# A change to a kernel

A Trainium2 kernel in raw Bass. Each change is traced through the code before it is run; then its result is given, and at the end why.

## The inputs

From the reference program:

~~~python
kernel_name = 'mk_seq_postln_d2_jaxref_r4_9bc4da'
~~~

The reference program's inputs, by name, type and shape:

~~~text
L0_attn_data: float32 [4, 1024, 1024]
L0_attn_weight: float32 [1024, 1024]
L0_attn_mask: int32 [1024, 1024]
L0_ffn_weight: float32 [1024, 1024]
L0_ffn_bias: float32 [1024]
L0_ffn_lora_A: float32 [3, 16, 1024]
L0_ffn_lora_B: float32 [3, 1024, 16]
L0_ffn_lora_start_indices: int32 [4]
L1_attn_Win: float32 [128, 1024]
L1_attn_bin: float32 [128]
L1_attn_ln1_w: float32 [4, 128]
L1_attn_ln1_b: float32 [4, 128]
L1_attn_phz_re: float32 [4, 128]
L1_attn_phz_im: float32 [4, 128]
L1_attn_lc_re: float32 [4, 128]
L1_attn_lc_im: float32 [4, 128]
L1_attn_sc_lin: float32 [4, 128]
L1_attn_ln2_w: float32 [4, 128]
L1_attn_ln2_b: float32 [4, 128]
L1_attn_W1: float32 [4, 512, 128]
L1_attn_b1: float32 [4, 512]
L1_attn_W2: float32 [4, 128, 512]
L1_attn_b2: float32 [4, 128]
L1_attn_lnl_w: float32 [128]
L1_attn_lnl_b: float32 [128]
L1_attn_Wout: float32 [1024, 128]
L1_attn_bout: float32 [1024]
L1_ffn_W: float32 [1024, 1024]
L1_ffn_b: float32 [1024]
L1_ffn_A: float32 [8, 16, 1024]
L1_ffn_B: float32 [8, 1024, 16]
L1_ffn_router_W: float32 [8, 1024]
L1_ffn_router_b: float32 [8]
~~~

## The kernel

This version passes the check below. Parts that the changes do not touch are left out, as marked.

~~~python
from contextlib import ExitStack
import concourse.bass as bass
from concourse import mybir
P = 128
D = 1024
KC = D // P
HALF = 512
BATCHES = 4
SEQ = 1024
TILES = BATCHES * SEQ // P
TPB = SEQ // P
TOKENS = BATCHES * SEQ
# ... lines 13 to 15 left out
UNITS = BATCHES * SEQ // HALF
# ... lines 17 to 20 left out
PARTS = 2 * KC
# ... lines 22 to 27 stand in the diff
I32 = mybir.dt.int32
ALU = mybir.AluOpType
ACT = mybir.ActivationFunctionType
AX = mybir.AxisListType.X
A_END, B_END, D_END = TILES, 2 * TILES, 3 * TILES
NB = D // 32
# ... lines 34 to 37 left out
def at_least(eng, semaphore, count):
    if count > 0:
        eng.wait_ge(semaphore, count)
# ... lines 41 to 46 left out
def mm_full(s):
    return mm_count(s, 1)
# ... lines 49 to 61 left out
def diagonals(n):
    return sum(part_place(i)[3] for i in range(n + 1))
# ... lines 64 to 71 left out
def part_bank(n):
    return 4 if n < BATCHES * PARTS or n % 2 == 0 else 7
# ... lines 74 to 91 left out
def build(nc, a, out):
# ... lines 93 to 100 left out
    X = CONST + 2880
    Y = X + 65536
    Z = Y + 65536
    R = Z + 28672
    W = R + 30720
    LAST = W + 15360
    used = [CONST]
    def at(name, offset, shape, dt=F32, align=32):
        return nc.alloc_sbuf_tensor_at(name, shape, dt, offset=offset, align_bytes=align)
    def small(name, shape, dt=F32):
        size = 4
        for n in shape[1:]:
            size *= n
        t = at(name, used[0], shape, dt, 16)
        used[0] += (size + 15) // 16 * 16
        assert used[0] <= X
        return t
    one = small("one", [P, 1])
    lnl_less = small("lnl_less", [P, 1])
    ident = small("ident", [P, P])
# ... lines 121 to 127 left out
    coef = small("coef", [P, 2 * BATCHES])
# ... lines 129 to 138 left out
    stats = small("stats", [P, 2, 2, 6])
# ... lines 140 to 145 left out
    c_stats = small("c_stats", [P, 2, 2, 6])
# ... lines 147 to 149 left out
    c_rstd = small("c_rstd", [P, 2])
# ... lines 151 to 160 stand in the diff
    rstd1, rstd2 = small("rstd1", [P, 2, 4]), small("rstd2", [P, 4])
# ... lines 162 to 192 left out
    row = at("row", Z + 20480, [P, 2, D])
# ... lines 194 to 206 left out
    b_in = at("b_in", R + 26624, [P, D])
# ... lines 208 to 211 left out
    wout_lo = at("wout_lo", R + 16384, [P, D], F32R)
    bias_rows = at("bias_rows", R, [P, D])
    cz = at("cz", R + 24576, [P, 2, 2, P], F32R)
    a_in = at("a_in", W, [P, 2, P])
    a_hi = at("a_hi", W + 1024, [P, 2, P], F32R)
    a_lo = at("a_lo", W + 2048, [P, 2, P], F32R)
# ... lines 218 to 223 stand in the diff
    block_on = at("block_on", W + 8192, [P, KC, NB])
    same_block = at("same_block", W + 9216, [P, P])
    centre = at("centre", W + 9728, [P, P])
    x = at("x", W, [P, HALF])
    z1 = at("z1", W + 3072, [P, HALF])
    squares1 = at("squares1", W + 5120, [P, HALF])
# ... lines 230 to 235 left out
    with ExitStack() as ctx:
        ps = ctx.enter_context(nc.psum_tensor("ps", [P, 8, HALF], F32))
        ps_x = ps[:, 2:4].rearrange("p b c -> p (b c)")
        ps_y = ps[:, 5:7].rearrange("p b c -> p (b c)")
        ps_h = ps[:, 7, 0:2 * P]
        ps_q, ps_l, ps_c = ps[:, 7, 0:KC], ps[0:1, 7, KC:KC + EXPERTS], ps[:, 7, 16:17]
# ... lines 242 to 248 stand in the diff
        small_loaded, win_loaded = sem("small_loaded"), sem("win_loaded")
        summed, spread, on_ready, masked = sem("summed"), sem("spread"), sem("on_ready"), sem("masked")
        diag_ready, w0_hi_ready, w0_lo_ready = sem("diag_ready"), sem("w0_hi_ready"), sem("w0_lo_ready")
        win_ready, win_hi_ready, win_lo_ready = sem("win_ready"), sem("win_hi_ready"), sem("win_lo_ready")
        centre_ready, bias_done, dve_done = sem("centre_ready"), sem("bias_done"), sem("dve_done")
# ... lines 254 to 260 stand in the diff
        a_loaded = [sem(f"a_loaded{i}") for i in range(2)]
# ... lines 262 to 268 stand in the diff
        h_stored = [sem(f"h_stored{i}") for i in range(2)]
# ... lines 270 to 289 left out
        zf_hi_ready, zf_lo_ready = sem("zf_hi_ready"), sem("zf_lo_ready")
# ... lines 291 to 297 stand in the diff
        totalled = [sem(f"totalled{i}") for i in range(2)]
        q_done, q_taken, l_done = sem("q_done"), sem("q_taken"), sem("l_done")
        shifted, exp_done, wide_ready = sem("shifted"), sem("exp_done"), sem("wide_ready")
        turned, coef_ready = sem("turned"), sem("coef_ready")
# ... lines 302 to 308 left out
            return (x_hi_third, x_lo_third) if s == 2 else (x_hi[:, x_slot(s)], x_lo[:, x_slot(s)])
# ... lines 310 to 315 stand in the diff
        def dense_out(s):
# ... lines 317 to 338 left out
        def _(sp):
# ... lines 340 to 342 left out
            def load_x(s):
                if s >= D_END:
                    return
                if s > B_END or A_END < s < B_END:
                    sp.wait_ge(x_turned, s - A_END)
# ... lines 348 to 361 left out
                else:
# ... lines 363 to 373 stand in the diff
                if n % PARTS < 4 and w_slot(n) >= 2:
                    sp.wait_ge(q_done, b - BATCHES + 1)
                if last >= 0 and not (w_slot(n) >= 2 and last < BATCHES * PARTS):
                    sp.wait_ge(w_hi_ready, last + 1)
# ... lines 378 to 384 stand in the diff
                if batch > 0:
# ... lines 386 to 389 left out
                sp.dma_start(b_in[:], a["expert_bt"]).then_inc(b_loaded, 16)
            def load_c(c):
# ... lines 392 to 395 left out
                if c == 0:
                    sp.wait_ge(mm_done, mm_full(B_END - 1))
                if c >= TPB + 3:
                    sp.wait_ge(c_stored[slot], 16 * c_uses(last))
# ... lines 400 to 406 stand in the diff
                if c >= TILES:
# ... lines 408 to 410 left out
                if c >= TPB + 2:
                    sp.wait_ge(c_mm, 2 * c - 2)
# ... lines 413 to 420 left out
            def store_z(m):
                sp.wait_ge(zf_hi_ready, m + 1)
                sp.wait_ge(zf_lo_ready, m + 1)
                for i, t in enumerate(zf_place(m)):
# ... lines 425 to 428 left out
                    sp.dma_start(x_first[:, k], a["x_t"][k]).then_inc(first_loaded[k], 16)
# ... lines 430 to 436 stand in the diff
            sp.dma_start(rw[:], a["router_w"]).then_inc(small_loaded, 16)
            sp.dma_start(rb[:], a["router_b"].partition_broadcast(1)).then_inc(small_loaded, 16)
            for s in range(2, A_END):
                load_x(s + 2)
# ... lines 441 to 447 stand in the diff
                b, j = batch_of(s), s % TPB
# ... lines 449 to 453 left out
                if b + 1 == BATCHES and j == 0:
                    sp.wait_ge(mm_done, mm_full(s - 1))
# ... lines 456 to 466 left out
            sp.dma_start(bias_rows[:], a["bout"].partition_broadcast(P)).then_inc(bout_loaded, 16)
            sp.dma_start(bias3[:], a["bias3"].partition_broadcast(P)).then_inc(bias3_loaded, 16)
# ... lines 469 to 524 left out
        def _(pe):
# ... lines 526 to 540 left out
            def terms(s, half, k, wall):
                bank, cols = ps[:, out_bank(s, half)], slice(half * HALF, (half + 1) * HALF)
# ... lines 543 to 546 left out
            def turn_x(s):
# ... lines 548 to 550 left out
                if s == A_END:
                    pe.wait_ge(evac_act, 2 * (A_END - 2) + 2)
# ... lines 553 to 558 left out
            def bank_free(s, half):
# ... lines 560 to 563 left out
                elif s == B_END + 1:
                    pe.wait_ge(c_added, 2 * (TPB + 2))
                elif s == B_END:
                    pe.wait_ge(z1_ready, LAST_END)
                else:
                    last = s - 2 if s == B_END + 2 else s - 1
                    pe.wait_ge(evac_dve, mm_count(last, half) - 2 * A_END)
            def product(s, half, chunks=range(KC)):
                if chunks[0] == 0:
                    if half == 0:
                        pe.wait_ge(hi_ready, s + 1)
                        pe.wait_ge(lo_ready, s + 1)
                    bank_free(s, half)
                wall = wall_x if s < A_END else walls[batch_of(s)]
                for k in chunks:
                    if s >= A_END and s % TPB == 0:
                        n = PARTS * batch_of(s) + 2 * k + half
                        pe.wait_ge(w_hi_ready, n + 1)
                        low_parts(pe, n)
                    last = terms(s, half, k, wall)
                if chunks[-1] == KC - 1:
                    last.then_inc(mm_done, 1)
            def weight_part(n):
# ... lines 587 to 604 stand in the diff
                if i == 0:
# ... lines 606 to 614 left out
            def turn_y(s):
# ... lines 616 to 619 left out
                for k in range(KC):
                    last = pe.transpose(ps_y[:, k * P:(k + 1) * P], row[:, s % 2, k * P:(k + 1) * P], ident[:])
                last.then_inc(y_turned, 1)
            def project_pair(pair):
                pe.wait_ge(y_hi_ready, 2 * pair + 2)
                pe.wait_ge(y_lo_ready, 2 * pair + 2)
                at_least(pe, h_evacuated, pair)
                if pair == 0:
                    pe.wait_ge(win_lo_ready, 1)
                for k in range(KC):
                    pe.matmul(ps_h, win_hi[:, k], y_hi[:, k], start=(k == 0), stop=False)
# ... lines 631 to 633 left out
            def first_biases():
                pe.wait_ge(small_loaded, 7 * 16)
                pe.wait_ge(centre_ready, 1)
                pe.matmul(ps[:, 6, 0:LAYERS + 1], centre[:], bias_in[:], start=True, stop=True).then_inc(bias_done, 1)
            def mlp_biases():
                pe.wait_ge(mlp_loaded, 2 * 16)
                pe.wait_ge(w_summed, BATCHES * PARTS)
# ... lines 641 to 685 left out
            def hidden(i):
                def step(n):
                    l, s, bank, cols = n // UNITS % 2, n % 2, ps[:, F0 + i % 2], slice(i * P, (i + 1) * P)
# ... lines 689 to 693 left out
                    if n == 0 and i == 1:
                        pe.wait_ge(h_evacuated, TILES // 2)
# ... lines 696 to 698 left out
                    pe.matmul(bank, w1_lo[:, l, cols], z2_hi[:, s], start=False, stop=True).then_inc(f_done, 1)
# ... lines 700 to 708 left out
            def read_out(c):
# ... lines 710 to 722 left out
                for half in range(2):
                    cols, bank = slice(half * HALF, (half + 1) * HALF), ps[:, first_bank + half]
                    if c == TPB + 2:
                        pe.wait_ge(evac_dve, mm_count(B_END + 1, half) - 2 * A_END)
                    if c > 0:
                        pe.wait_ge(c_added, 2 * (c - 1) + half + 1)
                    pe.matmul(bank, hi, wout_hi[:, cols], start=True, stop=False)
                    pe.matmul(bank, hi, wout_lo[:, cols], start=False, stop=False)
# ... lines 731 to 737 stand in the diff
                    last = pe.matmul(ps_q[:, k:k + 1], total[:, k * P:(k + 1) * P], token_weight[:],
# ... lines 739 to 745 left out
            def router_turn(batch):
                pe.wait_ge(wide_ready, batch + 1)
                pe.transpose(ps_c, wide[:].rearrange("b e r -> b (e r)"), ident[:1, :1]).then_inc(turned, 1)
            pe.wait_ge(consts, 3 + P // 32)
# ... lines 750 to 766 left out
# ... lines 767 to 776 stand in the diff
                     ("a", variance1), ("g", back(0)), ("g", back(1))]
# ... lines 778 to 786 stand in the diff
# ... lines 787 to 791 left out
                product(s, 1)
# ... lines 793 to 861 left out
        def _(act):
            def w0_hi(k):
                act.wait_ge(diag_ready, k + 1)
                act.activation(wall_x[:, k, 0], w0_in[:, k], ACT.Identity).then_inc(w0_hi_ready, 1)
            def split_x(s):
# ... lines 867 to 872 left out
                else:
                    act.wait_ge(x_turned, s - A_END + 1)
# ... lines 875 to 877 left out
                if s >= FIRST:
                    act.wait_ge(mm_done, mm_full(before_in_slot(s)))
                act.activation(flat(x_parts(s)[0]), src, ACT.Identity).then_inc(hi_ready, 1)
# ... lines 881 to 885 left out
            def normalise(s):
                i = s % 2
                act.wait_ge(ve_ready, 2 * s + 2)
                act.wait_ge(rstd_ready, s + 1)
                act.activation(shift[:, i:i + 1], minus_mean[:, i:i + 1], ACT.Identity, scale=rstd[:, i:i + 1])\
                   .then_inc(shift_ready, 1)
                act.wait_ge(shift_ready, s + 1)
                act.activation(row[:, i], row[:, i], ACT.Identity, bias=shift[:, i:i + 1], scale=rstd[:, i:i + 1])\
                   .then_inc(normed, 1)
                act.wait_ge(normed, s + 1)
# ... lines 896 to 914 stand in the diff
                       .then_inc(b_hi_ready, 1)
            def weight_hi(n):
                b, k, o, _ = part_place(n)
                act.wait_ge(w_summed, n + 1)
                if n % PARTS == 0:
# ... lines 920 to 924 left out
                    else:
                        act.wait_ge(mm_done, 2 * (A_END + TPB * (b - 1 if b < BATCHES + 1 else b - 1)))
# ... lines 927 to 935 left out
            def split_y(s):
                i = s - A_END
                act.wait_ge(y_turned, i + 1)
                act.activation(y_hi[:, :, i % 2 * P:(i % 2 + 1) * P], ps_y.rearrange("p (k t) -> p k t", k=KC),
                               ACT.Identity).then_inc(y_hi_ready, 1)
            def evacuate_h(pair):
                slot = pair % 2
                act.wait_ge(h_done, pair + 1)
                at_least(act, h_stored[slot], 16 * (pair // 2))
                act.activation(h_out[:, slot], ps_h, ACT.Identity, bias=bias_c[:, 0:1]).then_inc(h_evacuated, 1)
                act.wait_ge(h_evacuated, pair + 1)
                act.dma_start(h0[:, 2 * P * pair:2 * P * (pair + 1)], h_out[:, slot]).then_inc(h_stored[slot], 16)
# ... lines 948 to 993 left out
            def normalise_c(c):
                i, place = c % 2, c_place(c)
# ... lines 996 to 1004 left out
                act.dma_start(x3[c], place).then_inc(c_stored[c_slot(c)], 16)
# ... lines 1006 to 1021 left out
            for s in range(FIRST, A_END):
                n = s - PARTS
# ... lines 1024 to 1033 stand in the diff
                if s == 6:
                    act.wait_ge(win_ready, 1)
                    act.activation(flat(win_hi[:]), flat(win_in[:]), ACT.Identity).then_inc(win_hi_ready, 1)
# ... lines 1037 to 1042 left out
            for s in range(A_END, B_END):
# ... lines 1044 to 1055 stand in the diff
                if i % 2 and i >= 3:
                    evacuate_h((i - 3) // 2)
                if more:
# ... lines 1059 to 1066 left out
            for turn in range(EARLY, TURNS):
# ... lines 1068 to 1076 left out
                if turn == EARLY + 5:
                    act.wait_ge(wout_scaled, 1)
                    act.activation(wout_hi[:], wout[:], ACT.Identity).then_inc(wout_hi_ready, 1)
# ... lines 1080 to 1123 left out
        def _(dve):
            done = [0]
            def mark(ins):
                done[0] += 1
                ins.then_inc(dve_done, 1)
            def settle():
                dve.wait_ge(dve_done, done[0])
            def after(ins):
                mark(ins)
                settle()
# ... lines 1134 to 1137 left out
            def compare(k):
                dve.wait_ge(spread, k + 1)
                dve.tensor_scalar(block_on[:, k], ps[:, 6 + k % 2, 0:NB], 0.0, None, ALU.is_gt).then_inc(on_ready, 1)
            def add_identity(k):
                dve.wait_ge(ident_ready, 1)
                dve.wait_ge(masked, k + 1)
                diag = w0_in[:, k, k * P:(k + 1) * P]
                dve.tensor_tensor(diag, diag, ident[:], ALU.add).then_inc(diag_ready, 1)
# ... lines 1146 to 1149 left out
            def split_x(s):
# ... lines 1151 to 1153 left out
                if s >= FIRST:
                    dve.wait_ge(mm_done, mm_full(before_in_slot(s)))
                dve.tensor_tensor(lo, src, hi.bitcast(F32), ALU.subtract).then_inc(lo_ready, 1)
            def half_stats(s, half):
                i, cols = s % 2, slice(half * HALF, (half + 1) * HALF)
                if s < A_END:
                    dve.wait_ge(evac_act, mm_count(s, half))
                else:
# ... lines 1162 to 1167 left out
                    dve.wait_ge(stored[i], 16 * (s // 2))
# ... lines 1169 to 1178 stand in the diff
                dve.tensor_scalar(var_eps[:, i:i + 1], mean_var[:, i, 1:2], EPS, None, ALU.add).then_inc(ve_ready, 1)
                dve.tensor_scalar(minus_mean[:, i:i + 1], mean_var[:, i, 0:1], -1.0, None, ALU.mult)\
                   .then_inc(ve_ready, 1)
            def split_a(chunk):
                i = chunk % 2
                dve.wait_ge(a_hi_ready, chunk + 1)
                dve.tensor_tensor(a_lo[:, i], a_in[:, i], a_hi[:, i].bitcast(F32), ALU.subtract).then_inc(a_lo_ready, 1)
            def split_b(b):
                for half in range(2):
                    cols = slice(half * HALF, (half + 1) * HALF)
                    dve.wait_ge(b_hi_ready, 2 * b + half + 1)
                    dve.scalar_tensor_tensor(b_lo[:, cols], b_in[:, cols], coef[:, b:b + 1],
                                             b_hi[:, cols].bitcast(F32), ALU.mult, ALU.subtract)\
                       .then_inc(b_lo_ready, 1)
            def weight_sum(n):
                b, k, o, diagonal = part_place(n)
                part = w_place(n)
                dve.wait_ge(w_loaded[w_slot(n)], 16 * w_uses(n))
# ... lines 1197 to 1204 stand in the diff
                b, k, o, _ = part_place(n)
                cols = slice(o * HALF, (o + 1) * HALF)
                dve.wait_ge(w_hi_ready, n + 1)
                dve.tensor_tensor(walls[b][:, k, 1, cols], w_place(n), walls[b][:, k, 0, cols].bitcast(F32),
                                  ALU.subtract).then_inc(w_lo_ready, 1)
            def split_y(s):
                i = s - A_END
                cols = slice(i % 2 * P, (i % 2 + 1) * P)
                dve.wait_ge(y_hi_ready, i + 1)
                dve.tensor_tensor(y_lo[:, :, cols], ps_y.rearrange("p (k t) -> p k t", k=KC),
                                  y_hi[:, :, cols].bitcast(F32), ALU.subtract).then_inc(y_lo_ready, 1)
            def centre_win():
                dve.wait_ge(win_loaded, 16)
                after(dve.tensor_reduce(win_mean[:], win_in[:], AX, ALU.add))
                after(dve.tensor_scalar(win_mean[:], win_mean[:], 1.0 / P, None, ALU.mult))
                dve.tensor_tensor(win_in[:], win_in[:], win_mean[:].unsqueeze(2).broadcast_to([P, KC, P]),
                                  ALU.subtract).then_inc(win_ready, 1)
# ... lines 1222 to 1235 stand in the diff
                dve.wait_ge(win_hi_ready, 1)
                dve.tensor_tensor(win_lo[:], win_in[:], win_hi[:].bitcast(F32), ALU.subtract).then_inc(win_lo_ready, 1)
            def radii():
                mark(dve.tensor_tensor(sq_re[:], v("phz_re"), v("phz_re"), ALU.mult))
                after(dve.tensor_tensor(sq_im[:], v("phz_im"), v("phz_im"), ALU.mult))
# ... lines 1241 to 1403 left out
            def add_hidden(n):
                dve.wait_ge(o_done, FCH * (n + 1))
                dve.scalar_tensor_tensor(h[:, tokens(n)], ps[:, OUT], of_layer(bias_c[:, 1:], n), h[:, tokens(n)],
                                         ALU.add, ALU.add).then_inc(h_ready, 1)
# ... lines 1408 to 1411 left out
            def bias_sum():
                dve.wait_ge(row_product, 1)
                dve.wait_ge(bout_loaded, 16)
                for half in range(2):
                    cols = slice(half * HALF, (half + 1) * HALF)
# ... lines 1417 to 1427 left out
            def residual_half(c, half):
                i, slot, first_bank = c % 2, c_slot(c), 0 if c < TPB else 5
                place, cols = c_place(c), slice(half * HALF, (half + 1) * HALF)
                if half == 0:
                    dve.wait_ge(cx_loaded[slot], 16 * c_uses(c))
# ... lines 1433 to 1442 stand in the diff
                dve.tensor_scalar(c_var_eps[:, i:i + 1], c_mean_var[:, i, 1:2], EPS, None, ALU.add)\
# ... lines 1444 to 1450 left out
            def add_up(c, half):
                b, i, cols = c // TPB, c % TPB, slice(half * HALF, (half + 1) * HALF)
                part, sum_so_far, semaphore = c_place(c)[:, cols], total[:, cols], totalled[half]
                if i == 0:
                    return
# ... lines 1456 to 1462 stand in the diff
                        low_parts(dve, PARTS * (BATCHES + b) - 1)
# ... lines 1464 to 1469 left out
                else:
                    dve.tensor_tensor(sum_so_far, part, sum_so_far, ALU.add).then_inc(semaphore, 1)
# ... lines 1472 to 1487 left out
            def take_coef(batch):
                dve.wait_ge(turned, batch + 1)
                dve.tensor_copy(coef[:, BATCHES + batch:BATCHES + batch + 1], ps_c).then_inc(coef_ready, 1)
            dve.memset(mean_col[:], 1.0 / P).then_inc(consts, 1)
# ... lines 1492 to 1523 left out
            for s in range(FIRST, A_END):
                n = s - PARTS
# ... lines 1526 to 1535 stand in the diff
                    weight_lo(n)
                if s == 4:
# ... lines 1538 to 1545 stand in the diff
                if s == 11:
# ... lines 1547 to 1552 left out
            for s in range(A_END, B_END):
                b, j, i = batch_of(s), s % TPB, s - A_END
                n = PARTS * (b + 1) + 2 * j
                half_stats(s - 1, 1)
# ... lines 1557 to 1566 stand in the diff
                if b + 1 < BATCHES:
# ... lines 1568 to 1682 left out
        def _(pool):
# ... lines 1684 to 1695 left out
            def weight_lo(n):
                b, k, o, _ = part_place(n)
                cols = slice(o * HALF, (o + 1) * HALF)
# ... lines 1699 to 1729 left out
            def add_up(c):
# ... lines 1731 to 1742 left out
                else:
                    pool.wait_ge(totalled[1], c_sums(c) - 1)
                    pool.tensor_tensor(sum_so_far, part, sum_so_far, ALU.add).then_inc(totalled[1], 1)
            pool.memset(ident[:], 0.0).then_inc(consts, 1)
            pool.memset(same_block[:], 0.0).then_inc(consts, 1)
            pool.wait_ge(consts, 3)
            for i in range(P // 32):
                pool.memset(same_block[32 * i:32 * i + 32, 32 * i:32 * i + 32], 1.0).then_inc(consts, 1)
            pool.wait_ge(consts, 3 + P // 32)
            pool.affine_select(out=ident[:], in_=ident[:], compare_op=ALU.not_equal, fill=1.0, base=0,
                               pattern=[[-1, P]], channel_multiplier=1).then_inc(ident_ready, 1)
            mask(0)
# ... lines 1755 to 1772 stand in the diff
# ... lines 1773 to 1817 left out
def kernel(**inputs):
# ... lines 1819 to 1821 left out
    def arr(name):
        return np.asarray(inputs[name])
    laid = {
        "x_t": arr("L0_attn_data").reshape(TILES, P, KC, P).transpose(0, 3, 2, 1).reshape(TILES, P, D),
        "w0_t": arr("L0_attn_weight").T.reshape(KC, P, D),
# ... lines 1827 to 1834 stand in the diff
        "mlp1_t": arr("L1_attn_W1").transpose(2, 0, 1),
        "mlp2_t": arr("L1_attn_W2").reshape(LAYERS, P, FCH, P).transpose(3, 0, 2, 1),
        "mlp_b1": arr("L1_attn_b1").reshape(LAYERS, FCH, P).transpose(2, 0, 1),
        "lnl": np.stack([arr("L1_attn_lnl_w"), arr("L1_attn_lnl_b")], axis=1),
        "wout_t": arr("L1_attn_Wout").T,
# ... lines 1840 to 1857 left out
~~~

## The check

Each version is built for the chip and then run in the instruction-level simulator with its race detector on. The run must end, and the outputs must be finite and agree with the reference within bounds. A version can fail by a data race, a semaphore race, a deadlock, NaN or inf, wrong values, a read of memory that it has not written, or a refusal by the build. The simulator fills memory that was never written with NaN and refuses most reads of bytes that still belong to an earlier tile. The race detector takes semaphore waits and drains, with what follows from them, as order. Queue order serves between TensorE's matmuls and transposes, except in the row-tile case below; on another engine it does not order a compute instruction's write after an earlier compute instruction's read, whatever the distance. It also counts as data races, when nothing orders them, two engines on one PSUM bank and 32-partition quadrant, reads included; two matmuls from different row tiles of one tiling mode into one bank and quadrant; and two Pool instructions in which different Q7 cores both read or both write the same 16 partitions, the cores being counted from each operand's start partition. A wait on an engine's compute instruction covers its earlier compute instructions. Most reads of SBUF or PSUM bytes last written under another tensor's name are refused, padding included.

## Change 1, to the kernel above

~~~diff
--- before.py
+++ after.py
@@ -22,6 +22,8 @@
 FIRST = 3
 LAG = 6
 LEVELS = 10
+ADAPTERS, RANK = 3, 16
+LOW = 64
 VECS = ["phz_re", "phz_im", "lc_re", "lc_im", "sc_lin", "ln1_w", "ln1_b", "ln2_w", "ln2_b"]
 F32 = mybir.dt.float32
 F32R = mybir.dt.float32r
@@ -151,10 +153,12 @@
     c_shift = small("c_shift", [P, 2])
     used[0], after_values = first_values, used[0]
     bias_in = small("bias_in", [P, LAYERS + 1])
-    starts = small("starts", [48, 4], I32)
-    below = small("below", [48, 4, 4])
-    count = small("count", [48, 4])
-    adapter = small("adapter", [48, 2])
+    starts = small("starts", [P, 4], I32)
+    below = small("below", [P, 4, 4])
+    count = small("count", [P, 4])
+    group = small("group", [P, 2, ADAPTERS])
+    chosen = small("chosen", [P, ADAPTERS, 4])
+    low_row, row_sign = small("low_row", [P, 1]), small("row_sign", [P, 1])
     win_mean = small("win_mean", [P, KC])
     used[0] = max(used[0], after_values)
     var1, var2 = small("var1", [P, 2, 4]), small("var2", [P, 4])
@@ -218,6 +222,13 @@
     b_hi = at("b_hi", W + 3072, [P, D], F32R)
     b_lo = at("b_lo", W + 7168, [P, D], F32R)
     w_in = at("w_in", W + 11264, [P, 2, HALF])
+    lora_in = at("lora_in", R, [P, 2, D])
+    lora = at("lora", W, [P, 2, D], F32R)
+    b_rows = at("b_rows", W + 8192, [P, D], F32R)
+    a_rows = at("a_rows", W + 12288, [P, 2, P], F32R)
+    pick = at("pick", W + 13312, [P, 2, P], F32R)
+    place = at("place", W + 14336, [P, 2, P])
+    w_first = at("w_first", R + 26624, [P, 2, HALF])
     w_more = at("w_more", R + 8192, [P, 2, HALF])
     win_in = at("win_in", W + 3072, [P, KC, P])
     block_sum = at("block_sum", W + 7168, [P, KC, NB])
@@ -242,7 +253,7 @@
         S1, S2, MIX, OUT, F0 = 4, 3, 2, 5, 6
         def sem(name):
             return ctx.enter_context(nc.semaphore(name))
-        consts, ident_ready, adapter_parts = sem("consts"), sem("ident_ready"), sem("adapter_parts")
+        consts, ident_ready = sem("consts"), sem("ident_ready")
         mask_loaded = [sem(f"mask_loaded{k}") for k in range(KC)]
         w0_loaded = [sem(f"w0_loaded{k}") for k in range(KC)]
         first_loaded = [sem(f"first_loaded{t}") for t in range(FIRST)]
@@ -254,7 +265,7 @@
         x_loaded, x_turned = sem("x_loaded"), sem("x_turned")
         hi_ready, lo_ready, mm_done = sem("hi_ready"), sem("lo_ready"), sem("mm_done")
         evac_act, evac_dve = sem("evac_act"), sem("evac_dve")
-        stats_ready, ve_ready = sem("stats_ready"), sem("ve_ready")
+        ve_ready = sem("ve_ready")
         rstd_ready, shift_ready, normed = sem("rstd_ready"), sem("shift_ready"), sem("normed")
         stored = [sem(f"stored{i}") for i in range(2)]
         bias1_loaded, bias3_loaded = sem("bias1_loaded"), sem("bias3_loaded")
@@ -262,7 +273,9 @@
         w_loaded = [sem(f"w_loaded{i}") for i in range(4)]
         b_loaded, b_hi_ready, b_lo_ready = sem("b_loaded"), sem("b_hi_ready"), sem("b_lo_ready")
         a_hi_ready, a_lo_ready = sem("a_hi_ready"), sem("a_lo_ready")
-        w_diag, w_product, w_summed = sem("w_diag"), sem("w_product"), sem("w_summed")
+        lora_loaded, lora_hi_ready, lora_ready = sem("lora_loaded"), sem("lora_hi_ready"), sem("lora_ready")
+        pick_ready, a_picked, b_picked = sem("pick_ready"), sem("a_picked"), sem("b_picked")
+        w_product, w_summed = sem("w_product"), sem("w_summed")
         w_hi_ready, w_lo_ready, w_lo_pool = sem("w_hi_ready"), sem("w_lo_ready"), sem("w_lo_pool")
         y_turned, y_hi_ready, y_lo_ready = sem("y_turned"), sem("y_hi_ready"), sem("y_lo_ready")
         h_done, h_evacuated = sem("h_done"), sem("h_evacuated")
@@ -291,7 +304,7 @@
         zf_stored = [sem(f"zf_stored{i}") for i in range(2)]
         cx_loaded = [sem(f"cx_loaded{i}") for i in range(3)]
         cz_loaded = [sem(f"cz_loaded{i}") for i in range(2)]
-        c_mm, c_added, c_stats_ready = sem("c_mm"), sem("c_added"), sem("c_stats_ready")
+        c_mm, c_added = sem("c_mm"), sem("c_added")
         c_ve_ready = sem("c_ve_ready")
         c_rstd_ready, c_shift_ready, c_normed = sem("c_rstd_ready"), sem("c_shift_ready"), sem("c_normed")
         c_stored = [sem(f"c_stored{i}") for i in range(3)]
@@ -310,6 +323,8 @@
         def flat(ap):
             return ap.rearrange("p k t -> p (k t)")
         def w_place(n):
+            if n < BATCHES * PARTS:
+                return w_first[:, n % 2]
             return w_in[:, n % 2] if w_slot(n) < 2 else w_more[:, n % 2]
         def c_place(c):
             return c_first[:, c] if c < TPB else cx[c_slot(c)][:]
@@ -363,11 +378,10 @@
                     sp.dma_start(x_in[:], a["x_t"][s]).then_inc(x_loaded, 16)
             def load_a(n):
                 chunk = n // 2
-                at_least(sp, a_hi_ready, chunk - 1)
-                at_least(sp, a_lo_ready, chunk - 1)
+                sp.wait_ge(a_hi_ready, chunk - 1)
+                at_least(sp, a_lo_ready, chunk - 1 - BATCHES * KC)
                 k = chunk % KC
-                a_from = a["lora_a"] if n < BATCHES * PARTS else a["expert_a"]
-                sp.dma_start(a_in[:, chunk % 2], a_from[:, k * P:(k + 1) * P]).then_inc(a_loaded[chunk % 2], 16)
+                sp.dma_start(a_in[:, chunk % 2], a["expert_a"][:, k * P:(k + 1) * P]).then_inc(a_loaded[chunk % 2], 16)
             def load_w(n):
                 b, k, o, _ = part_place(n)
                 last, w_from = w_before(n), a["w1_t"] if b < BATCHES else a["w3_t"]
@@ -378,7 +392,7 @@
                     low_parts(sp, last)
                 sp.dma_start(w_place(n), w_from[k][:, o * HALF:(o + 1) * HALF]).then_inc(w_loaded[w_slot(n)], 16)
             def load_part(n):
-                if n % 2 == 0:
+                if n % 2 == 0 and n >= BATCHES * PARTS:
                     load_a(n)
                 load_w(n)
             def load_b(batch):
@@ -400,7 +414,7 @@
                     sp.wait_ge(totalled[0], c_sums(last))
                     sp.wait_ge(totalled[1], c_sums(last))
                 if c >= TPB and c % TPB == 2:
-                    sp.wait_ge(b_lo_ready, 2 * (BATCHES + c // TPB))
+                    sp.wait_ge(b_lo_ready, 2 * (c // TPB))
                 sp.wait_ge(stored[c % 2], 16 * ((A_END + c) // 2 + 1))
                 sp.dma_start(c_place(c), x2[c]).then_inc(cx_loaded[slot], 16)
             def load_z(c):
@@ -430,7 +444,7 @@
             load_x(FIRST)
             sp.dma_start(win_in[:], a["win_t"]).then_inc(win_loaded, 16)
             sp.dma_start(bias_in[:], a["bias_stack"]).then_inc(small_loaded, 16)
-            sp.dma_start(starts[:], a["starts"].partition_broadcast(48)).then_inc(small_loaded, 16)
+            sp.dma_start(starts[:], a["starts"].partition_broadcast(P)).then_inc(small_loaded, 16)
             sp.dma_start(vec[:], a["vec"]).then_inc(small_loaded, 16)
             sp.dma_start(lnl[:], a["lnl"]).then_inc(small_loaded, 16)
             sp.dma_start(b1_in[:], a["mlp_b1"]).then_inc(small_loaded, 16)
@@ -441,7 +455,8 @@
                 if s == 10:
                     sp.wait_ge(mm_done, mm_full(2))
                     sp.dma_start(bias1[:], a["bias1"].partition_broadcast(P)).then_inc(bias1_loaded, 16)
-                    sp.dma_start(b_in[:], a["lora_bt"]).then_inc(b_loaded, 16)
+                    sp.dma_start(lora_in[:, 0], a["lora_a"]).then_inc(lora_loaded, 16)
+                    sp.dma_start(lora_in[:, 1], a["lora_bt"]).then_inc(lora_loaded, 16)
                 if s >= PARTS - 1 and s < 2 * PARTS - 1:
                     load_part(s - PARTS + 1)
             for s in range(A_END, B_END):
@@ -587,18 +602,34 @@
                 b, k, o, _ = part_place(n)
                 i, cols = n // 2 % 2, slice(o * HALF, (o + 1) * HALF)
                 pe.wait_ge(a_hi_ready, n // 2 + 1)
-                pe.wait_ge(a_lo_ready, n // 2 + 1)
                 if n % PARTS == 0:
                     pe.wait_ge(b_hi_ready, 2 * b + 2)
-                    pe.wait_ge(b_lo_ready, 2 * b + 2)
+                bank = ps[:, part_bank(n)]
                 if n < BATCHES * PARTS:
                     at_least(pe, w_summed, n)
-                else:
-                    pe.wait_ge(w_summed, n - 1)
-                bank = ps[:, part_bank(n)]
+                    pe.matmul(bank, a_rows[:, i], b_rows[:, cols], start=True, stop=True).then_inc(w_product, 1)
+                    return
+                pe.wait_ge(a_lo_ready, n // 2 + 1 - BATCHES * KC)
+                if n % PARTS == 0:
+                    pe.wait_ge(b_lo_ready, 2 * (b - BATCHES) + 2)
+                pe.wait_ge(w_summed, n - 1)
                 pe.matmul(bank, a_hi[:, i], b_hi[:, cols], start=True, stop=False)
                 pe.matmul(bank, a_hi[:, i], b_lo[:, cols], start=False, stop=False)
                 pe.matmul(bank, a_lo[:, i], b_hi[:, cols], start=False, stop=True).then_inc(w_product, 1)
+            def pick_b(b, half):
+                if half == 0:
+                    pe.wait_ge(pick_ready, b + 1)
+                    pe.wait_ge(lora_ready, 2)
+                    at_least(pe, w_summed, PARTS * b)
+                else:
+                    pe.wait_ge(b_hi_ready, 2 * b + 1)
+                pe.matmul(ps[:, 4], pick[:, 1], lora[:, 1, half * HALF:(half + 1) * HALF], start=True, stop=True)\
+                  .then_inc(b_picked, 1)
+            def pick_a(chunk):
+                k, i = chunk % KC, chunk % 2
+                at_least(pe, a_hi_ready, chunk - 1)
+                pe.matmul(ps[:, 7, HALF // 2 + P * i:HALF // 2 + P * (i + 1)], pick[:, 0], lora[:, 0, k * P:(k + 1) * P],
+                          start=True, stop=True).then_inc(a_picked, 1)
             def pair_part(s, i):
                 n = PARTS * batch_of(s) + i
                 _, k, o, _ = part_place(n)
@@ -731,7 +762,7 @@
                     pe.matmul(bank, lo, wout_hi[:, cols], start=False, stop=True).then_inc(c_mm, 1)
             def reduce_total(batch):
                 pe.wait_ge(g_ready, FCH * MLP_END)
-                pe.wait_ge(consts, 9 + P // 32)
+                pe.wait_ge(consts, 8 + P // 32)
                 for half in range(2):
                     pe.wait_ge(totalled[half], (TPB - 1) * (batch + 1))
                 for k in range(KC):
@@ -767,10 +798,16 @@
             for s in range(FIRST, A_END):
                 if s == A_END - 1:
                     turn_x(A_END)
+                if s >= PARTS and s % 2 == 0:
+                    pick_a((s - PARTS) // 2)
                 product(s, 0)
+                if s == PARTS - 1:
+                    pick_b(0, 0)
                 if s >= PARTS:
                     weight_part(s - PARTS)
                 product(s, 1)
+                if s == PARTS - 1:
+                    pick_b(0, 1)
                 if s == 8:
                     first_biases()
             order = [("f", spread_rstd2), ("b", spread_rstd1), ("g", hidden(2)), ("g", hidden(3)), ("e", mix_in),
@@ -778,9 +815,18 @@
             order_end = [("f", hidden(0)), ("e", variance2), ("g", back(2)), ("g", back(3)), ("f", hidden(1))]
             for s in range(A_END, B_END):
                 b, j, i = batch_of(s), s % TPB, s - A_END
+                if b + 1 < BATCHES and j == 0:
+                    pick_b(b + 1, 0)
+                if b + 1 < BATCHES:
+                    pick_a(KC * (b + 1) + j)
                 if s + 1 < B_END:
                     turn_x(s + 1)
-                product(s, 0)
+                if b + 1 < BATCHES and j == 0:
+                    product(s, 0, range(KC // 2))
+                    pick_b(b + 1, 1)
+                    product(s, 0, range(KC // 2, KC))
+                else:
+                    product(s, 0)
                 if i % 2 and i >= 3:
                     project_pair((i - 3) // 2)
                 if b + 1 < BATCHES:
@@ -896,19 +942,29 @@
                 act.dma_start(dense_out(s), row[:, i]).then_inc(stored[i], 16)
             def split_a(chunk):
                 i = chunk % 2
-                act.wait_ge(a_loaded[i], 16 * (chunk // 2 + 1))
                 at_least(act, w_product, 2 * chunk - 2)
+                if chunk < BATCHES * KC:
+                    act.wait_ge(a_picked, chunk + 1)
+                    act.activation(a_rows[:, i], ps[:, 7, HALF // 2 + P * i:HALF // 2 + P * (i + 1)], ACT.Identity)\
+                       .then_inc(a_hi_ready, 1)
+                    return
+                act.wait_ge(a_loaded[i], 16 * (chunk // 2 + 1 - BATCHES * KC // 2))
                 act.activation(a_hi[:, i], a_in[:, i], ACT.Identity).then_inc(a_hi_ready, 1)
+            def take_b(b, half):
+                at_least(act, w_product, PARTS * b)
+                act.wait_ge(b_picked, 2 * b + half + 1)
+                act.activation(b_rows[:, half * HALF:(half + 1) * HALF], ps[:, 4], ACT.Identity).then_inc(b_hi_ready, 1)
+            def lora_hi(i):
+                act.wait_ge(lora_loaded, 2 * 16)
+                act.wait_ge(win_lo_ready, 1)
+                act.wait_ge(bias_done, 1)
+                act.activation(lora[:, i], lora_in[:, i], ACT.Identity, scale=row_sign[:]).then_inc(lora_hi_ready, 1)
             def split_b(b):
-                at_least(act, w_product, PARTS * b)
-                act.wait_ge(b_loaded, 16 * max(1, b - 2))
-                if b == 0:
-                    act.wait_ge(win_lo_ready, 1)
-                    act.wait_ge(bias_done, 1)
+                act.wait_ge(w_product, PARTS * b)
+                act.wait_ge(b_loaded, 16 * (b - BATCHES + 1))
                 if b == BATCHES:
                     act.wait_ge(c_mm, 2 * TPB)
-                if b >= BATCHES:
-                    act.wait_ge(coef_ready, b - BATCHES + 1)
+                act.wait_ge(coef_ready, b - BATCHES + 1)
                 for half in range(2):
                     cols = slice(half * HALF, (half + 1) * HALF)
                     act.activation(b_hi[:, cols], b_in[:, cols], ACT.Identity, scale=coef[:, b:b + 1])\
@@ -1024,10 +1080,16 @@
                 split_x(s + 1)
                 if n >= 0 and n % 2 == 0:
                     split_a(n // 2)
+                if s == 12:
+                    lora_hi(0)
+                if s == 13:
+                    lora_hi(1)
                 if n == 0:
-                    split_b(0)
+                    take_b(0, 1)
                 normalise(s - 1)
                 evacuate(s, 0)
+                if s == PARTS - 1:
+                    take_b(0, 0)
                 if n >= 0:
                     weight_hi(n)
                 evacuate(s, 1)
@@ -1044,12 +1106,14 @@
                 b, j, i = batch_of(s), s % TPB, s - A_END
                 n = PARTS * (b + 1) + 2 * j
                 more = b + 1 < BATCHES
+                if more and j == 0:
+                    take_b(b + 1, 0)
+                if more:
+                    split_a(n // 2)
                 if s + 1 < B_END:
                     split_x(s + 1)
-                if more:
-                    split_a(n // 2)
-                    if j == 0:
-                        split_b(b + 1)
+                if more and j == 0:
+                    take_b(b + 1, 1)
                 normalise(s - 1)
                 if more:
                     weight_hi(n)
@@ -1169,10 +1233,10 @@
                     dve.tensor_tensor(row[:, i, cols], ps[:, out_bank(s, half)], bias[:, cols], ALU.add)\
                        .then_inc(evac_dve, 1)
                     dve.wait_ge(evac_dve, mm_count(s, half) - 2 * A_END)
-                dve.bn_stats(stats[:, i, half], row[:, i, cols]).then_inc(stats_ready, 1)
+                mark(dve.bn_stats(stats[:, i, half], row[:, i, cols]))
             def aggregate(s):
                 i = s % 2
-                dve.wait_ge(stats_ready, mm_full(s))
+                settle()
                 after(dve.bn_aggr(mean_var[:, i], stats[:, i].rearrange("p a b -> p (a b)")))
                 at_least(dve, rstd_ready, s - 1)
                 at_least(dve, shift_ready, s - 1)
@@ -1197,8 +1261,7 @@
                 if diagonal:
                     first = k * P - o * HALF
                     diag = part[:, first:first + P]
-                    dve.tensor_tensor(diag, diag, ident[:], ALU.add).then_inc(w_diag, 1)
-                    dve.wait_ge(w_diag, diagonals(n))
+                    after(dve.tensor_tensor(diag, diag, ident[:], ALU.add))
                 dve.wait_ge(w_product, n + 1)
                 dve.tensor_tensor(part, ps[:, part_bank(n)], part, ALU.add).then_inc(w_summed, 1)
             def weight_lo(n):
@@ -1222,14 +1285,40 @@
                 dve.tensor_scalar(centre[:], ident[:], -1.0 / P, None, ALU.add).then_inc(centre_ready, 1)
             def adapter_coef():
                 dve.wait_ge(small_loaded, 7 * 16)
-                dve.wait_ge(adapter_parts, 2)
-                after(dve.memset(coef[:], 0.0))
+                dve.wait_ge(ident_ready, 1)
+                for i, first in enumerate((0, LOW)):
+                    rows = ident[:, first:first + ADAPTERS * RANK]
+                    mark(dve.tensor_reduce(group[:, i], rows.rearrange("p (a j) -> p a j", j=RANK), AX, ALU.add))
                 for b in range(BATCHES):
-                    after(dve.tensor_scalar(below[:, b], starts[:], float(b), None, ALU.is_le))
+                    mark(dve.tensor_scalar(below[:, b], starts[:], float(b), None, ALU.is_le))
+                settle()
+                mark(dve.tensor_tensor(group[:, 0], group[:, 0], group[:, 1], ALU.add))
                 after(dve.tensor_reduce(count[:], below[:], AX, ALU.add))
-                after(dve.tensor_tensor(adapter[:, 0:1], adapter[:, 0:1], adapter[:, 1:2], ALU.add))
-                after(dve.tensor_scalar(adapter[:, 0:1], adapter[:, 0:1], 2.0, None, ALU.add))
-                after(dve.tensor_scalar(coef[:48, 0:BATCHES], count[:], adapter[:, 0:1], None, ALU.is_equal))
+                for i in range(ADAPTERS):
+                    mark(dve.tensor_scalar(chosen[:, i], count[:], float(i + 2), None, ALU.is_equal))
+                settle()
+                after(dve.tensor_scalar(coef[:, 0:BATCHES], chosen[:, 0], group[:, 0, 0:1], None, ALU.mult))
+                for i in range(1, ADAPTERS):
+                    after(dve.scalar_tensor_tensor(coef[:, 0:BATCHES], chosen[:, i], group[:, 0, i:i + 1],
+                                                   coef[:, 0:BATCHES], ALU.mult, ALU.add))
+            def pick_places():
+                mark(dve.memset(low_row[:], 0.0))
+                after(dve.memset(place[:], 0.0))
+                mark(dve.memset(low_row[LOW:], 1.0))
+                for i in range(2):
+                    for g, first in enumerate(((0, 0, LOW), (0, LOW, 0))[i]):
+                        rows = ident[:, first:first + ADAPTERS * RANK]
+                        mark(dve.tensor_reduce(place[:, i, RANK * g:RANK * (g + 1)],
+                                               rows.rearrange("p (a j) -> p j a", j=RANK), AX, ALU.add))
+                settle()
+                after(dve.tensor_scalar(row_sign[:], low_row[:], -2.0, 1.0, ALU.mult, ALU.add))
+            def choose(b):
+                at_least(dve, a_picked, KC * b)
+                dve.tensor_scalar(pick[:], place[:], coef[:, b:b + 1], None, ALU.mult).then_inc(pick_ready, 1)
+            def lora_low(i):
+                dve.wait_ge(lora_hi_ready, i + 1)
+                dve.scalar_tensor_tensor(lora[:, i], lora_in[:, i], low_row[:], lora[:, i].bitcast(F32), ALU.mult, ALU.add)\
+                   .then_inc(lora_ready, 1)
             def take_biases():
                 dve.wait_ge(bias_done, 1)
                 after(dve.tensor_copy(bias_c[:], ps[:, 6, 0:LAYERS + 1]))
@@ -1433,10 +1522,10 @@
                 dve.wait_ge(c_mm, 2 * c + half + 1)
                 dve.tensor_tensor(place[:, cols], ps[:, first_bank + half], place[:, cols], ALU.add).then_inc(c_added, 1)
                 dve.wait_ge(c_added, 2 * c + half + 1)
-                dve.bn_stats(c_stats[:, i, half], place[:, cols]).then_inc(c_stats_ready, 1)
+                mark(dve.bn_stats(c_stats[:, i, half], place[:, cols]))
             def residual_end(c):
                 i = c % 2
-                dve.wait_ge(c_stats_ready, 2 * c + 2)
+                settle()
                 after(dve.bn_aggr(c_mean_var[:, i], c_stats[:, i].rearrange("p a b -> p (a b)")))
                 at_least(dve, c_rstd_ready, c - 1)
                 at_least(dve, c_shift_ready, c - 1)
@@ -1456,7 +1545,7 @@
                 dve.wait_ge(c_normed, c + 1)
                 if i == 1:
                     if b == 0:
-                        dve.wait_ge(consts, 9 + P // 32)
+                        dve.wait_ge(consts, 8 + P // 32)
                     else:
                         dve.wait_ge(q_done, b)
                         dve.wait_ge(w_hi_ready, PARTS * (BATCHES + b))
@@ -1526,10 +1615,10 @@
                 half_stats(s - 1, 1)
                 aggregate(s - 1)
                 split_x(s + 1)
-                if n >= 0 and n % 2 == 0:
-                    split_a(n // 2)
-                if n == 0:
-                    split_b(0)
+                if s == PARTS - 2:
+                    choose(0)
+                if s == A_END - 1:
+                    choose(1)
                 half_stats(s, 0)
                 if n >= 0:
                     weight_sum(n)
@@ -1538,8 +1627,12 @@
                     centre_win()
                 if s == 6:
                     adapter_coef()
+                if s == 7:
+                    pick_places()
                 if s == 9:
                     take_biases()
+                if s in (12, 13):
+                    lora_low(s - 12)
                 if s == 10:
                     radii()
                     bias_factor()
@@ -1557,10 +1650,8 @@
                 aggregate(s - 1)
                 if s + 1 < B_END:
                     split_x(s + 1)
-                if b + 1 < BATCHES:
-                    split_a(n // 2)
-                    if j == 0:
-                        split_b(b + 1)
+                if j == TPB - 1 and b + 2 < BATCHES:
+                    choose(b + 2)
                 half_stats(s, 0)
                 if s > B_END - EARLY:
                     scale1(s - 1 - B_END + EARLY)
@@ -1755,18 +1846,13 @@
             pool.memset(minus_half[:], -0.5).then_inc(consts, 1)
             pool.memset(token_weight[:], 1.0 / (ROUTED_END - ROUTED_START)).then_inc(consts, 1)
             pool.memset(routed[:], 1.0).then_inc(consts, 1)
-            pool.memset(adapter[:], 1.0).then_inc(consts, 1)
             mask(1)
-            pool.wait_ge(consts, 7 + P // 32)
+            pool.wait_ge(consts, 6 + P // 32)
             pool.affine_select(out=routed[:, 0:1], in_=routed[:, 0:1], compare_op=ALU.is_ge, fill=0.0,
                                base=P - ROUTED_START, pattern=[[0, 1]], channel_multiplier=1).then_inc(consts, 1)
             pool.affine_select(out=routed[:, 1:2], in_=routed[:, 1:2], compare_op=ALU.is_ge, fill=0.0,
                                base=ROUTED_END - 1 - (TPB - 1) * P, pattern=[[0, 1]], channel_multiplier=-1)\
                 .then_inc(consts, 1)
-            for i in range(2):
-                pool.affine_select(out=adapter[:, i:i + 1], in_=adapter[:, i:i + 1], compare_op=ALU.is_ge,
-                                   fill=0.0, base=-16 * (i + 1), pattern=[[0, 1]], channel_multiplier=1)\
-                    .then_inc(adapter_parts, 1)
             for k in range(2, KC):
                 mask(k)
             order = [("d", rotate_back(0)), ("d", rotate_back(1)), ("b", rotate), ("a", root1), ("e", root2)]
@@ -1827,8 +1913,8 @@
         "mask_t": arr("L0_attn_mask").T.reshape(KC, P, D),
         "w1_t": arr("L0_ffn_weight").T.reshape(KC, P, D),
         "bias1": arr("L0_ffn_bias"),
-        "lora_a": np.pad(arr("L0_ffn_lora_A").reshape(48, D), ((0, P - 48), (0, 0))),
-        "lora_bt": np.pad(arr("L0_ffn_lora_B").transpose(0, 2, 1).reshape(48, D), ((0, P - 48), (0, 0))),
+        "lora_a": np.tile(np.pad(arr("L0_ffn_lora_A").reshape(48, D), ((0, 16), (0, 0))), (2, 1)),
+        "lora_bt": np.tile(np.pad(arr("L0_ffn_lora_B").transpose(0, 2, 1).reshape(48, D), ((0, 16), (0, 0))), (2, 1)),
         "starts": arr("L0_ffn_lora_start_indices"),
         "win_t": arr("L1_attn_Win").T.reshape(KC, P, P).transpose(1, 0, 2),
         "vec": np.stack([arr(f"L1_attn_{n}").T for n in VECS], axis=1),
~~~

### Trace

1. The hunks in order.
 - Constants `ADAPTERS, RANK, LOW`.
 - Small area: `starts`, `below`, `count` go to 128 partitions; `group`, `chosen`, `low_row`, `row_sign` are new; `adapter` goes.
 - W and R areas: `lora_in` (R, 8192 B), `lora` (W, 8192 B), `b_rows` (W+8192), `a_rows` (W+12288), `pick` (W+13312), `place` (W+14336), `w_first` (R+26624, the bytes of `b_in`).
 - Semaphores: `adapter_parts`, `stats_ready`, `w_diag`, `c_stats_ready` go; `lora_*`, `pick_ready`, `a_picked`, `b_picked` come.
 - `w_place`, `load_a`, `load_part`, `load_c` counts, the 128-row `starts` load, the `lora_in` loads at s=10.
 - PE: `weight_part` is one matmul for n < 64; `pick_b` writes bank 4; `pick_a` writes bank 7, columns 256 to 511; `consts` 9 becomes 8; new calls in the A and B loops.
 - ACT: `split_a`, `take_b`, `lora_hi`, `split_b`; the B loop is reordered.
 - DVE: `bn_stats` marked, `w_diag` replaced by `after`, `adapter_coef`, `pick_places`, `choose`, `lora_low`.
 - Pool: one memset and two selects fewer. Host: LoRA rows are tiled twice at 0 and 64.

2. Selection arithmetic. `group[p,0,a]` sums `ident[p,16a:16a+16]`, plus the same at 64, so rows 16a.. and 64+16a.. give 1. `chosen[:, i]` is count == i+2. The old test was count == 2 + [p>=16] + [p>=32], the same adapter. Each dependent DVE step is behind `settle()` or `after`. The result in `coef[:, 0:4]` is 0 or 1 on all 128 rows.

3. High and low split. `row_sign` is 1 below row 64 and -1 above. `lora_hi` stores the rounded signed value; `lora_low` adds `lora_in*low_row`. Rows 0 to 47 hold hi and rows 64 to 111 hold x - hi. `place` puts A as (hi, hi, lo) and B as (hi, lo, hi), so one K=128 product gives hi·hi + hi·lo + lo·hi. The zero columns 48 to 127 are covered by `dve.memset(place[:], 0.0)`. Values agree with the old three matmuls.

4. Does ACT read `row_sign` before DVE writes it? DVE writes it at s=7. ACT at s=11 has run `normalise(10)`, which waits `ve_ready` 22, raised by DVE in iteration 11. That closes it for `lora_hi(0)` at s=12.

5. Does `lora` overwrite `win_in` (W+3072..7168) too soon? `act.wait_ge(win_lo_ready, 1)` and `bias_done` come first; the last reader named in the printed code is `win_lo`. The `centre` bytes under `b_rows` were last read by the bias matmul, covered by `bias_done`. What else sits at R when `lora_in` lands is in omitted lines; the load follows `mm_full(2)`.

6. Counts. `consts`: base 3 + 4 blocks; one memset fewer makes both 9 to 8 and 7 to 6. `a_loaded` for chunk 32: 16*(16+1-16) = 16, right. `b_loaded` for b=4: 16, right. `a_lo_ready` for n=64: 32+1-32 = 1, right. `b_lo_ready` for b=4: 2, right.

7. Bank 4. `pick_b(b+1,0)` waits `w_summed` 16(b+1), so DVE has finished reading bank 4. `pick_b(.,1)` waits `b_hi_ready` 2b+1, so ACT has taken half 0. `weight_part` at n%16==0 waits `b_hi_ready` 2b+2. Bank 4 is ordered on both sides.

8. First start. `pick_b(0,0)` at s=15 needs `pick_ready` 1 (DVE s=14) and `lora_ready` 2 (DVE s=13); ACT `take_b(0,0)` is late in s=15. No cycle shows. `choose(1)` at s=31 waits `a_picked` 8, given by `pick_a(7)` at PE s=30.

9. Bank 7, `pick_a` against `split_a`. `pick_a(c)` waits `a_hi_ready` c-1 only, so chunk c-2 is taken. Could ACT still be reading chunk c-1 from the other half of the same bank? The preceding `weight_part` for chunk c-1 runs on PE first and waits `a_hi_ready` c. That closes this pair.

10. Bank 7 also holds `ps_h = ps[:, 7, 0:2 * P]`. PE writes it in `project_pair`, and ACT reads it in `evacuate_h` on all partitions. The Trainium skill's PSUM page says two engines touching one bank and quadrant collide even at disjoint columns. The question is whether `pick_a` is ordered after `evacuate_h`.
 Take i=3 (s=35). PE: `pick_a(11)`, `turn_x(36)`, `product(35,0)`, `project_pair(0)` raising `h_done` 1, weight part 22, `product(35,1)`, weight part 23. ACT in the same iteration: `split_a(11)`, `split_x(36)`, `normalise(34)`, `weight_hi(22)`, `evacuate_h(0)`.
 Take i=4: b=0, j=4, so PE starts with `pick_a(12)`. It waits `a_hi_ready` 11, which is `split_a(10)`, from ACT iteration 2. It then writes bank 7, columns 256 to 383.

11. Does another PE wait between `project_pair(0)` and `pick_a(12)` follow `evacuate_h(0)`?
 - Weight parts: `a_hi_ready` 12 is `split_a(11)`, before `evacuate_h(0)` on ACT.
 - `w_summed` 23 means DVE has finished part 22; that sum needs `w_product`, not ACT's later work.
 - `product(35,1)` has `bank_free`, which waits `evac_dve` for tile 34; DVE makes that from bias and products.
 - Any `turn_y` there can need at most `normed` of tile 34 (before the evacuation) and the split of tile 33. `project_pair(0)` itself already waits `y_hi_ready` 2, so that split also precedes `evacuate_h(0)`.
 - `h_evacuated` is waited for by `project_pair(1)`, at i=5, after `pick_a(12)`.
 `split_a(12)` follows `evacuate_h(0)` on ACT but waits for `pick_a(12)`, so it gives no order the other way. Lines 787 to 791 and those after `product(s, 1)` are left out; nothing printed indicates an `h_evacuated` wait there.

12. The same pattern recurs at i=6, 8 and so on to i=22. At i=8 `pick_b(2,0)` adds `w_summed` 32, reaching DVE behind `weight_lo` of the previous part, hence `weight_hi(n)`, which ACT issues before `evacuate_h`. It does not cover the read either.

13. Accumulation in bank 7 is safe on PE's side: `project_pair` issues its whole group together, so the `start=True` of `pick_a` clears bits only between groups.

14. Weighing. Arithmetic, counts and bank 4 hold; the small area's total cannot be formed from the printed lines. The ACT read of `ps_h` in `evacuate_h(0)` and the PE write of `pick_a(12)` share bank 7 and all quadrants with no printed wait between them. An order-based detector should report it whatever the timing; only an omitted wait would save it. The forecast is a PSUM bank conflict.

Verdict before the run: it fails with a data race (chance of passing: 13 in 100).

### Result

The version failed with a data race.

~~~text
PsumBankConflict: PSUM bank conflict (core 0): PE WRITE(ps) and the earlier Activation READ(ps) both use PSUM bank 7, partitions 0-31, and nothing orders them: the earlier instruction is Activation instruction #254 and engine PE is only synchronized with Activation instructions through #253.
Prior Instruction I-11836 : ACT Activation wait:S[a_picked]>=12 out=[dt.float32r@a_rows_163_set+128:[[256, 128], [1, 128]]] in=[dt.float32@ps_set+3968:[[4096, 128], [1, 128]], 0, 1, 0] func=ActivationFunctionType.Identity  update:S[a_hi_ready]++1
Current Instruction I-3495 :  PE Matmult wait:S[win_lo_ready]>=1 out=[dt.float32@ps_set+3584:[[4096, 128], [1, 256]]] in=[dt.float32r@y_hi_139_set:[[2048, 128], [1, 256]], dt.float32r@win_hi_180_set:[[1024, 128], [1, 128]]] start_tensor_calc=True stop_tensor_calc=False tile_size=(128, 128) tile_position=(0, 0) 
~~~

## Trying a fix

The message names a neighbour of step 10's pair, in the other direction. The earlier read is Activation #254, `split_a(11)`: it waits `a_picked` 12 and reads `ps` from 3968, bank 7, columns 384 to 511. The write is the first matmul of `project_pair(0)`, at 3584, columns 0 to 255. In iteration i=3 PE runs `pick_a(11)`, `product(35, 0)`, then that projection; its wait for `a_hi_ready` 12 comes only with the later weight part. PE is ordered through #253 only. The new `pick_a` in bank 7 set this off. Pair p runs at i=2p+3, after chunk 2p+11, so `project_pair` needs count 2p+12, capped at 32. The printed `pick_a(12)` also lacks `evacuate_h(0)`; chunk c needs `h_evacuated` (c-10)//2. Both waits keep the bank layout.

~~~diff
--- before.py
+++ after.py
@@ -629,4 +629,5 @@
                 k, i = chunk % KC, chunk % 2
                 at_least(pe, a_hi_ready, chunk - 1)
+                at_least(pe, h_evacuated, (chunk - KC - 2) // 2)
                 pe.matmul(ps[:, 7, HALF // 2 + P * i:HALF // 2 + P * (i + 1)], pick[:, 0], lora[:, 0, k * P:(k + 1) * P],
                           start=True, stop=True).then_inc(a_picked, 1)
@@ -656,4 +657,5 @@
                 pe.wait_ge(y_lo_ready, 2 * pair + 2)
                 at_least(pe, h_evacuated, pair)
+                pe.wait_ge(a_hi_ready, min(2 * pair + KC + 4, BATCHES * KC))
                 if pair == 0:
                     pe.wait_ge(win_lo_ready, 1)
~~~

Each projection now follows the last `split_a` read, and each `pick_a` follows the last evacuation. For chunk 11, `split_a` needs `w_product` 20 and `a_picked` 12, both raised before `project_pair(0)`. `evacuate_h(0)` precedes `split_a(12)` on ACT and needs nothing from `pick_a(12)`, so no cycle shows. The cap of 32 is met after batch 3. The remaining risk is a second fault after s=35, in the reused W and R bytes or a left-out wait; a pass is more likely than not. Chance of passing: 70 in 100.

The patched version passed the check.

The pass confirms that both waits together satisfy the detector; neither was run alone, so the `h_evacuated` hunk is not proven necessary, and the patched version was not run on a chip. One sentence of the try needs a correction: `a_hi_ready` reaches 32 with `split_a(31)` at i=23, the last tile of batch 2, so the cap is met before the tiles of batch 3 and not after them. This cures the fault. It gives up overlapping `project_pair` with its iteration's `split_a`, and `pick_a` with the preceding evacuation. Calling `project_pair` after that iteration's weight parts, which wait `a_hi_ready`, is another possible place for the first order; that was not run.

## Why change 1 failed

The rule is in the check and the Trainium skill's PSUM page: two engines that access the same bank and quadrant at the same time collide even at disjoint columns, which raises an error and mostly gives wrong read data. A chip run that overlapped them would be harmed; not run.

Before the change, `split_a` read `a_in` in SBUF, and the evacuation of `ps_h` was covered by `at_least(pe, h_evacuated, pair)`.

The trace in hindsight. The bank and engines were right, but the reported pair was not reached. Steps 10 and 11, which hold, decided the forecast on a different pair of accesses. Step 9 tested `split_a` reads only against the next `pick_a`, and no step tested them against `project_pair`.

The trace's own pair is a likely second fault that no run has named: the patched version orders it, but never ran without that wait. Step 11 rested on left-out lines, 787 to 791 and parts of `bank_free` and `turn_y`; step 5 left R open. The patched version met no failure over R, in the simulator only.

To carry over. When a change adds an access to a PSUM bank already in use, list every engine's reads and writes of that bank. For each pair from two different engines that share a quadrant, check in both directions that a semaphore wait orders them, disjoint columns and pairs of reads included.
